# A change to a kernel

A Trainium2 kernel in raw Bass. Each change is traced through the code before it is run; then its result is given, and at the end why.

## The inputs

From the reference program:

~~~python
kernel_name = 'mk_xattn_ffn_d1_seqx_r8_d4f3e3'
~~~

The reference program's inputs, by name, type and shape:

~~~text
x: float32 [8, 56, 256]
ctx_2048: float32 [8, 1500, 256]
mask_BxS2_ik0: int32 [8, 1500]
L0_xattn_Wq: float32 [256, 256]
L0_xattn_bq: float32 [256]
L0_xattn_Wk: float32 [256, 256]
L0_xattn_bk: float32 [256]
L0_xattn_Wv: float32 [256, 256]
L0_xattn_bv: float32 [256]
L0_xattn_Wo: float32 [256, 256]
L0_xattn_bo: float32 [256]
L0_xattn_ln_gamma: float32 [256]
L0_xattn_ln_beta: float32 [256]
L0_xattn_residual_scale: float32 []
L0_ffn_gate_w: float32 [256, 64]
L0_ffn_bias: float32 [64]
L0_ffn_w_gate: float32 [64, 256, 96]
L0_ffn_w_up: float32 [64, 256, 96]
L0_ffn_w_down: float32 [64, 96, 256]
L0_ffn_ws_gate: float32 [256, 96]
L0_ffn_ws_up: float32 [256, 96]
L0_ffn_ws_down: float32 [96, 256]
~~~

## The kernel

This version passes the check below. Parts that the changes do not touch are left out, as marked.

~~~python
from contextlib import ExitStack
import concourse.bass as bass
from concourse import mybir
F32 = mybir.dt.float32
I32 = mybir.dt.int32
BF16 = mybir.dt.bfloat16
F32R = mybir.dt.float32r
ALU = mybir.AluOpType
ACT = mybir.ActivationFunctionType
AX = mybir.AxisListType
B, S, H = 8, 56, 256
NH, HD = 16, 16
T = 1500
CH = 12
PAIRS = CH // 2
TP = T // CH
TPE = TP + TP % 2
PARTS = 3
CPP = CH // PARTS
TOK = B * S
NT = 4
TT = TOK // NT
KH = 2
HPH = NH // KH
HPG = HPH // 2
GR = HPG * HD
# ... lines 27 to 36 left out
EARLY = NT - 1
LIMIT = 10000.0
# ... lines 39 to 42 left out
def build(nc, x, ctx_in, mask_in, Wq, bq, Wk, bk, Wv, bv, Wo, bo, gamma, beta, rs, gate_w, rbias,
          w_gate, w_up, w_down, ws_gate, ws_up, ws_down, out):
    with ExitStack() as st:
        def sb(name, shape, dt=F32):
            return st.enter_context(nc.sbuf_tensor(name, shape, dt))
        def sem(name):
            return st.enter_context(nc.semaphore(name))
        PS = st.enter_context(nc.psum_tensor("PS", [128, 8, 512], F32))
        ident = sb("ident", [128, 128])
        ident_b = sb("ident_b", [128, 128], BF16)
        head_mask = sb("head_mask", [128, HPG])
        before = sb("before", [TT, TT])
# ... lines 55 to 64 left out
        rs_bc = sb("rs_bc", [TT, 1])
        mask_i = sb("mask_i", [TP, B, CH], I32)
        room = sb("room", [128, PARTS * CPP * H + 3 * NH * S + 4 * NH * (HD + 1)])
        room_r = sb("room_r", [128, 2 * NT * H + 2 * NT * GE * SLOT + 4 * TOK + 8 * H], F32R)
        used = [0, 0]
        def place(parts, pattern, rounded=False, **dims):
# ... lines 71 to 75 left out
            return (room_r if rounded else room)[0:parts, at:at + size].rearrange(pattern, **dims)
# ... lines 77 to 79 left out
        p_sb = place(TP, "p (b k q) -> p b k q", b=3, k=KH, q=HPH * S)
# ... lines 81 to 89 left out
        attend = sb("attend", [TP, B, CH])
        sc_scale = sb("sc_scale", [TP, B, CH])
        sc_bias = sb("sc_bias", [TP, B, CH])
# ... lines 93 to 98 left out
        xn = sb("xn", [TT, NT, H])
        xh = sb("xh", [TT, NT, H])
        clean_a = sb("clean_a", [128, NT * H])
        clean_m = sb("clean_m", [128, NT * H], I32)
# ... lines 103 to 105 left out
        q_hi = sb("q_hi", [128, KH, TOK], F32R)
        q_lo = sb("q_lo", [128, KH, TOK], F32R)
        q_bd = place(128, "p (b l k h s) -> p b l k h s", True, b=2, l=2, k=KH, h=HPH, s=S)
# ... lines 109 to 112 left out
        o_all = sb("o_all", [128, NT, B, S])
# ... lines 114 to 116 left out
        o_tok = q_raw[0:TT].rearrange("p k t -> p (k t)")[:, 0:EARLY * NH * (HD + 1)].rearrange(
            "p (i h x) -> p i h x", i=EARLY, h=NH)
        ao = sb("ao", [TT, NT, H])
        delta = sb("delta", [TT, NT, H])
# ... lines 121 to 155 left out
        x_first_in, x_in, b_in, mask_in_s, small_in = sem("x_first_in"), sem("x_in"), sem("b_in"), sem("mask_in"), sem("small_in")
        w_in = [sem(f"w_in{w}") for w in range(4)]
        ctx_loaded = [sem(f"ctx_loaded{j}") for j in range(PARTS)]
        ew_loaded = [sem(f"ew_loaded{j}") for j in range(QUAD)]
        out_done = sem("out_done")
        pool_step, dve_step = sem("pool_step"), sem("dve_step")
        ident_ready, pads_ready, consts = sem("ident_ready"), sem("pads_ready"), sem("consts")
        var_ready, rstd_ready = sem("var_ready"), sem("rstd_ready")
        wT_psum, wT_ready, w_lo_ready = sem("wT_psum"), sem("wT_ready"), sem("w_lo_ready")
        xh_ready, xT_psum, xT_ready = sem("xh_ready"), sem("xT_psum"), sem("xT_ready")
        q_psum, q_saved, qT_ready = sem("q_psum"), sem("q_saved"), sem("qT_ready")
        q_first_ready, qbd_ready, mask_ready = sem("q_first_ready"), sem("qbd_ready"), sem("mask_ready")
        cT_psum, cT_hi_ready, cT_ready = sem("cT_psum"), sem("cT_hi_ready"), sem("cT_ready")
        k_psum, kv_psum, k_raw, k_hi_ready, kT_ready, v_ready = (sem("k_psum"), sem("kv_psum"), sem("k_raw"), sem("k_hi_ready"),
                                                         sem("kT_ready"), sem("v_ready"))
        s_psum, exp_done, p_ready, pv_done, o_saved = (sem("s_psum"), sem("exp_done"), sem("p_ready"),
# ... lines 172 to 178 stand in the diff
        xn_hi_ready, xs_ready = sem("xn_hi_ready"), sem("xs_ready")
        put_ready, putb_ready = sem("put_ready"), sem("putb_ready")
        buf_psum, buf_ready = sem("buf_psum"), sem("buf_ready")
        gu_psum, actg_ready, sw_ready, h_ready = sem("gu_psum"), sem("actg_ready"), sem("sw_ready"), sem("h_ready")
        hT_psum, hT_ready = sem("hT_psum"), sem("hT_ready")
        z_psum, z_saved, eo_ready = sem("z_psum"), sem("z_saved"), sem("eo_ready")
        combined = sem("combined")
        y_ready = sem("y_ready")
        block = st.enter_context(nc.Block())
        turned_bank = PS[:, 0, 0:KH * 2 * TP].rearrange("p (k c t) -> p k c t", k=KH, c=2)
        key_bank = PS[:, 1, 0:KH * 2 * TPE].rearrange("p (j t) -> p j t", j=KH)
        value_bank = PS[0:TP, 2, :].rearrange("p (c d) -> p c d", c=2)
        spare = PS[:, 0:3:2, :]
        first_pair = PS[:, 6:8, :]
        lower, upper = slice(0, GR), slice(GR, 2 * GR)
        def score_banks(n):
            return PS[0:TP, 3 + 2 * (n % 2):5 + 2 * (n % 2), 0:HPH * S]
        def y_bank(i):
            return PS[0:TT, i // 2, (i % 2) * H:(i % 2 + 1) * H]
        buf_banks = PS[:, 2:4, 0:2 * GE * CAP].rearrange("p k (g e s) -> p k g e s", g=2, e=GE)
        gu_bank = PS[:, 4, 0:4 * F].rearrange("p (c u f) -> p c u f", c=2, u=2)
        sw_bank = PS[:, 4, 4 * F:4 * F + 12].rearrange("p (c e w) -> p c e w", c=2, e=2)
        hT_bank = PS[0:F, 5, 0:GE * SLOT]
        def after(eng, s, value):
            if isinstance(value, int) and value <= 0:
                return
            eng.wait_ge(s, value)
        ctx_v = ctx_in.rearrange("b (p c) d -> b p c d", c=CH)
# ... lines 207 to 212 left out
        def _(sp):
            def load_ctx(b, j):
                sp.dma_start(ctx_sb[:, j], ctx_v[b, :, j * CPP:(j + 1) * CPP, :]).then_inc(ctx_loaded[j], 16)
            def load_experts(g, c):
                for u, w in enumerate((wg_v, wu_v)):
# ... lines 218 to 230 left out
            small = ((bo_bc, bo), (gamma_bc, gamma), (beta_bc, beta), (rbias_bc, rbias), (rs_bc, rs))
# ... lines 232 to 239 left out
            with sp.Fori(1, B) as b:
                for j in range(PARTS):
                    sp.wait_ge(cT_psum, b * PAIRS - PAIRS + (j + 1) * CPP // 2)
# ... lines 243 to 252 left out
        def _(pool):
            done = [0]
            def step(ins):
                done[0] += 1
                ins.then_inc(pool_step, 1)
                pool.wait_ge(pool_step, done[0])
# ... lines 259 to 264 left out
            step(nc.gpsimd.memset(head_mask[:], 1.0))
            for r, rows in enumerate((lower, upper)):
                step(nc.gpsimd.affine_select(out=head_mask[rows], in_=head_mask[rows], compare_op=ALU.is_ge, fill=0.0,
                                             base=0, pattern=[[-HD, HPG]], channel_multiplier=1))
                step(nc.gpsimd.affine_select(out=head_mask[rows], in_=head_mask[rows], compare_op=ALU.is_ge, fill=0.0,
                                             base=HD - 1, pattern=[[HD, HPG]], channel_multiplier=-1))
            nc.gpsimd.memset(v_sb[:, :, :, HD:], 1.0).then_inc(pads_ready, 1)
            def inverse_roots(i0, i1, count):
                pool.wait_ge(var_ready, count)
                nc.gpsimd.tensor_tensor(rstd[:, i0:i1], var_eps[:, i0:i1], neg_half[:, i0:i1], ALU.pow).then_inc(rstd_ready, 1)
            inverse_roots(0, 1, 1)
            pool.wait_ge(ident_ready, 1)
            nc.gpsimd.tensor_copy(ident_b[:], ident[:])
# ... lines 278 to 295 stand in the diff
            nc.gpsimd.iota(slot_no[:], pattern=[[1, SLOT]], base=0, channel_multiplier=0,
                           allow_small_or_imprecise_dtypes=True).then_inc(consts, 1)
            inverse_roots(1, NT, 2)
            pool.wait_ge(qT_ready, 2)
            pool.wait_ge(small_in, 9 * 16)
            nc.gpsimd.tensor_tensor(x_sb[:], x_sb[:], beta_bc[:].unsqueeze(1).to_broadcast([TT, NT, H]), ALU.add
                                    ).then_inc(xb_ready, 1)
# ... lines 303 to 308 stand in the diff
                pool.wait_ge(xn_hi_ready, count)
                nc.gpsimd.tensor_tensor(xn_lo[:, i0:i1], xn[:, i0:i1], xn_hi[:, i0:i1].bitcast(F32),
                                        ALU.subtract).then_inc(xs_ready, 1)
            token_rest(0, EARLY, 1)
            inverse_roots(EARLY, NT, 5)
            inverse_roots(EARLY, NT, 6)
            token_rest(EARLY, NT, 2)
            def narrow(g, c):
                pool.wait_ge(put_ready, g + 1)
                after(pool, z_psum, (g - 2) * 3 + 2)
                after(pool, gu_psum, g - 1)
                p = put[:, c % 2].bitcast(F32).rearrange("p i e s -> p i (e s)")
                nc.gpsimd.tensor_tensor(put_b[:, c % 2], p, p, ALU.mult).then_inc(putb_ready, 1)
# ... lines 322 to 327 left out
        def _(act):
# ... lines 329 to 331 left out
            act.dma_start(mask_i[:], mask_in.rearrange("b (p c) -> p b c", c=CH)).then_inc(mask_in_s, 16)
            act.wait_ge(ident_ready, 1)
            nc.scalar.activation(warm[:], ident[0:1, 0:1], ACT.Exp)
            def weight_in(w, dst):
                act.wait_ge(wT_psum, w + 1)
                nc.scalar.copy(dst, PS[:, 3 + w % 3, :].rearrange("p (k o) -> p k o", k=KH)).then_inc(wT_ready, 1)
# ... lines 338 to 341 left out
            def exp_logits(i0, i1, count):
                act.wait_ge(logit_psum, count)
                nc.scalar.activation(neg[:, i0:i1], PS[0:TT, 0, i0 * E:i1 * E].rearrange("p (i e) -> p i e", i=i1 - i0),
# ... lines 345 to 348 left out
                nc.scalar.copy(cT_hi[:, m % 2, :, :, 0:TP], turned_bank).then_inc(cT_hi_ready, 1)
            def keys_hi(n, m):
                act.wait_ge(k_raw, n + 1)
                after(act, s_psum, n * 2 - 2)
                for group, rows in enumerate((lower, upper)):
                    nc.scalar.copy(k_split[rows, m % 2, :, group], kT[rows]).then_inc(k_hi_ready, 1)
            def exps(n, b, c):
                act.wait_ge(s_psum, n + 1)
                after(act, pv_done, n - 2)
                nc.scalar.activation(p_sb[:, c % 3], score_banks(c), ACT.Exp, bias=sc_bias[:, b, c:c + 1],
                                     scale=sc_scale[:, b, c:c + 1]).then_inc(exp_done, 1)
# ... lines 360 to 369 stand in the diff
                if u == 10:
                    exp_logits(0, EARLY, 1)
            def batch(b, last, beside=nothing, before_it=0):
                for m in range(PAIRS):
                    n = b * PAIRS + m
                    exps(n * 2, b, 2 * m)
                    beside(before_it + m)
                    if m + 1 < PAIRS or not last:
                        keys_hi(n + 1, m + 1)
                    exps(n * 2 + 1, b, 2 * m + 1)
                    if m + 2 < PAIRS or not last:
# ... lines 381 to 391 left out
            batch(1, False, queries_beside, PAIRS)
# ... lines 393 to 395 left out
            batch(B - 1, True, rest_beside, PAIRS)
            def token_hi(i0, i1, count):
                act.wait_ge(xh_ready, count)
                nc.scalar.copy(xn_hi[:, i0:i1], xn[:, i0:i1]).then_inc(xn_hi_ready, 1)
            token_hi(0, EARLY, 3)
            turned_rows(EARLY, NT, spare, aoT_psum, 2, aoT_ready)
            turned_rows(EARLY, NT, spare, xT_psum, 4, xT_ready)
# ... lines 403 to 405 left out
            nc.scalar.activation(sh_g, PS[0:F, 3, 0:TOK], ACT.Silu).then_inc(shg_ready, 1)
            def group(g, c):
# ... lines 408 to 411 left out
                for p in range(2):
                    act.wait_ge(z_psum, g * 3 + p + 1)
                    nc.scalar.copy(putT[:, c % 2, p], PS[:, 6 + (3 * c + p) % 2, 0:TOK // 2].bitcast(BF16)
# ... lines 415 to 419 left out
                nc.scalar.copy(eo_hi[:, c % 2], PS[:, 6 + (3 * c + 2) % 2, :].rearrange("p (k d) -> p k d", k=2)
                               ).then_inc(z_saved, 1)
            for c in range(QUAD):
                group(c, c)
            with act.Fori(1, GROUPS // QUAD) as q:
                for c in range(QUAD):
                    group(q * QUAD + c, c)
        @block.vector
        def _(dve):
            done = [0]
            def step(ins):
                done[0] += 1
                ins.then_inc(dve_step, 1)
                dve.wait_ge(dve_step, done[0])
            def clean_bounds(dst, src, parts, cols):
                a, m = clean_a[0:parts, 0:cols], clean_m[0:parts, 0:cols]
                nc.vector.tensor_scalar(m, src, 0.0, 0.0, ALU.mult, ALU.is_equal)
                nc.vector.tensor_scalar(a, src, 0.0, LIMIT, ALU.max, ALU.min)
                step(nc.vector.tensor_scalar(dst, src, 0.0, -LIMIT, ALU.min, ALU.max))
            def clean_join(dst, src, parts, cols):
                a, m = clean_a[0:parts, 0:cols], clean_m[0:parts, 0:cols]
                step(nc.vector.tensor_tensor(dst, dst, a, ALU.add))
                step(nc.vector.copy_predicated(dst, m, src))
            def add_delta(i0, i1, count):
                for i in range(i0, i1):
                    ins = nc.vector.scalar_tensor_tensor(out=xn[:, i], in0=delta[:, i], scalar=mv[:, i, 0:1], in1=gamma_bc[:],
                                                         op0=ALU.subtract, op1=ALU.mult)
                step(ins)
                dve.wait_ge(xb_ready, 1)
                dve.wait_ge(rstd_ready, count)
                for i in range(i0, i1):
                    ins = nc.vector.scalar_tensor_tensor(out=x1[:, i], in0=xn[:, i], scalar=rstd[:, i:i + 1], in1=x_sb[:, i],
                                                         op0=ALU.mult, op1=ALU.add)
                step(ins)
            def moments(i0, i1, src):
# ... lines 455 to 460 left out
                nc.vector.tensor_scalar(var_eps[:, i0:i1], mv[:, i0:i1, 1], EPS, None, ALU.add).then_inc(var_ready, 1)
            def normalise(i0, i1, dst, src, count):
                dve.wait_ge(rstd_ready, count)
                for i in range(i0, i1):
                    ins = nc.vector.tensor_scalar(dst[:, i], src[:, i], mv[:, i, 0:1], rstd[:, i:i + 1],
                                                  ALU.subtract, ALU.mult)
# ... lines 467 to 473 left out
            normalise(0, 1, xn, x_sb, 1)
            clean_bounds(xh[:, 0], xn[:, 0], TT, H)
            clean_join(xh[:, 0], xn[:, 0], TT, H)
            nc.vector.memset(den[:], 0.0).then_inc(xh_ready, 1)
            def weight_lo(w):
                dve.wait_ge(wT_ready, w + 2)
                nc.vector.tensor_tensor(wkv_lo[:, w], PS[:, 4 + w, :].rearrange("p (k o) -> p k o", k=KH),
# ... lines 481 to 485 left out
            step(nc.vector.tensor_scalar(sc_scale[:], attend[:], 1.0 / HD ** 0.5, None, ALU.mult))
            nc.vector.tensor_scalar(sc_bias[:], attend[:], 50.0, -50.0, ALU.mult, ALU.add).then_inc(mask_ready, 1)
# ... lines 488 to 493 left out
            def keys(n, m):
                dve.wait_ge(k_psum, n + 1)
                after(dve, kT_ready, n * 2)
                nc.vector.tensor_tensor(kT[:], key_bank, bqk[:, 1].unsqueeze(2).to_broadcast([128, KH, 2 * TPE]),
                                        ALU.add).then_inc(k_raw, 1)
            def keys_lo(n, m):
                after(dve, s_psum, n * 2 - 2)
                for group, (rows, to) in enumerate(((lower, upper), (upper, lower))):
                    dve.wait_ge(k_hi_ready, n * 2 + group + 1)
                    nc.vector.tensor_tensor(k_split[to, m % 2, :, group], kT[rows], k_split[rows, m % 2, :, group].bitcast(F32),
                                            ALU.subtract).then_inc(kT_ready, 1)
            def values(n, m):
                dve.wait_ge(kv_psum, n + 1)
                after(dve, pv_done, n * 2 - 2)
                nc.vector.tensor_tensor(
                    v_pair[:, m % 2, :, :, 0:HD], value_bank.rearrange("p c (h d) -> p (c h) d", d=HD).rearrange("p (c h) d -> p c h d", c=2),
                    bv_bc[0:TP].rearrange("p (h d) -> p h d", h=NH).unsqueeze(1).to_broadcast([TP, 2, NH, HD]),
                    ALU.add).then_inc(v_ready, 1)
# ... lines 512 to 514 left out
            def sigmoids(i0, i1, count):
                n, tiles = i1 - i0, slice(i0, i1)
                dve.wait_ge(neg_ready, count)
                step(nc.vector.tensor_scalar(neg[:, tiles], neg[:, tiles], 1.0, None, ALU.add))
                step(nc.vector.reciprocal(score[:, tiles], neg[:, tiles]))
                step(nc.vector.tensor_tensor(biased[:, tiles], score[:, tiles], rbias_bc[:].unsqueeze(1).to_broadcast([TT, n, E]), ALU.add))
# ... lines 521 to 525 left out
            def pick_groups(i0, i1):
                tiles = slice(i0, i1)
                step(nc.vector.tensor_tensor(gsc[:, tiles, 0:NG], top_g[:, tiles, :, 0], top_g[:, tiles, :, 1], ALU.add))
                first_best(i0, i1, gsc, g_left, NG, TOPG)
                step(nc.vector.tensor_scalar(g_pick[:, tiles], g_left[:, tiles, 0:NG], TAKEN, None, ALU.is_equal))
                step(nc.vector.tensor_scalar(g_off[:, tiles], g_pick[:, tiles], HUGE, -HUGE, ALU.mult, ALU.add))
# ... lines 532 to 539 left out
            def route_experts(i0, i1):
                n, tiles = i1 - i0, slice(i0, i1)
                cand_g = cand[:, tiles, 0:E].rearrange("p i (k e) -> p i k e", k=NG)
                step(nc.vector.tensor_tensor(cand_g, biased[:, tiles].rearrange("p i (k e) -> p i k e", k=NG),
                                             g_pick[:, tiles].unsqueeze(3).to_broadcast([TT, n, NG, EPG]), ALU.mult))
                step(nc.vector.tensor_tensor(cand_g, cand_g, g_off[:, tiles].unsqueeze(3).to_broadcast([TT, n, NG, EPG]), ALU.add))
                first_best(i0, i1, cand, e_left, E, TOPK)
                nc.vector.tensor_scalar(pick[:, tiles], e_left[:, tiles, 0:E], TAKEN, None, ALU.is_equal).then_inc(pick_ready, 1)
            def token_weights(i0, i1, count):
# ... lines 549 to 551 left out
                step(nc.vector.tensor_tensor(wt, sc, pk, ALU.mult))
                step(nc.vector.tensor_reduce(ws, wt, AX.X, ALU.add))
                step(nc.vector.reciprocal(ws, ws))
                step(nc.vector.tensor_tensor(wt, wt, ws.unsqueeze(2).to_broadcast([TT, n, E]), ALU.mult))
                step(nc.vector.tensor_scalar(wt, wt, SCALE, None, ALU.mult))
            def weight_parts(i0, i1):
                rest, left, parts = wtok[:, i0:i1], w_rest[:, i0:i1], w3[:, i0:i1]
                for part in range(3):
                    step(nc.vector.tensor_copy(parts[:, :, :, part], rest))
                    if part < 2:
                        step(nc.vector.tensor_tensor(left, rest, parts[:, :, :, part], ALU.subtract))
                        rest = left
            def token_slots(i0, i1, count):
                dve.wait_ge(pos_psum, count)
                pos = PS[0:TT, 7 - i0 // EARLY, i0 * E:i1 * E].rearrange("p (i e) -> p i e", i=i1 - i0)
                fit, sl, pk = (t[:, i0:i1] for t in (fits, slot, pick))
                nc.vector.tensor_scalar(fit, pos, float(CAP), None, ALU.is_lt)
                step(nc.vector.tensor_scalar(sl, pos, 1.0, None, ALU.add))
                step(nc.vector.tensor_tensor(fit, fit, pk, ALU.mult))
                step(nc.vector.tensor_tensor(sl, sl, fit, ALU.mult))
                step(nc.vector.tensor_scalar(sl, sl, -1.0, None, ALU.add))
            def clean_bounds2(dst, src, parts, k, cols):
                a, m = (t[0:parts, 0:k * cols].rearrange("p (k c) -> p k c", k=k) for t in (clean_a, clean_m))
                nc.vector.tensor_scalar(m, src, 0.0, 0.0, ALU.mult, ALU.is_equal)
                nc.vector.tensor_scalar(a, src, 0.0, LIMIT, ALU.max, ALU.min)
                step(nc.vector.tensor_scalar(dst, src, 0.0, -LIMIT, ALU.min, ALU.max))
            def clean_join2(dst, src, parts, k, cols):
                a, m = (t[0:parts, 0:k * cols].rearrange("p (k c) -> p k c", k=k) for t in (clean_a, clean_m))
                step(nc.vector.tensor_tensor(dst, dst, a, ALU.add))
                step(nc.vector.copy_predicated(dst, m, src))
            def queries_saved(i0, i1, banks, count):
                dve.wait_ge(q_psum, count)
                for j in range(KH):
                    ins = nc.vector.tensor_scalar(q_raw[:, j, 0:(i1 - i0) * TT], banks[:, j, 0:(i1 - i0) * TT],
                                                  bqk[:, 0, j:j + 1], None, ALU.add).then_inc(q_saved, 1)
                dve.wait_ge(q_saved, KH * count)
            def queries_split(i0, i1):
                cols = slice(i0 * TT, i1 * TT)
                step(nc.vector.tensor_copy(q_hi[:, :, cols], qT[:, :, 0:(i1 - i0) * TT]))
                nc.vector.tensor_tensor(q_lo[:, :, cols], qT[:, :, 0:(i1 - i0) * TT], q_hi[:, :, cols].bitcast(F32),
                                        ALU.subtract).then_inc(qT_ready, 1)
            def attention_output(i0, i1, heads):
                d, r, p = (t[:, i0 * NH:i1 * NH] for t in (den, rden, psum_p))
                step(nc.vector.tensor_copy(d, heads[:, :, HD]))
                step(nc.vector.reciprocal(r, d))
                step(nc.vector.tensor_tensor(p, d, r, ALU.mult))
                step(nc.vector.scalar_tensor_tensor(out=p, in0=p, scalar=1e-8, in1=d, op0=ALU.add, op1=ALU.mult))
                step(nc.vector.reciprocal(r, p))
                nc.vector.tensor_tensor(ao[:, i0:i1].rearrange("p i (h d) -> p (i h) d", d=HD), heads[:, :, 0:HD],
                                        r.unsqueeze(2).to_broadcast([TT, (i1 - i0) * NH, HD]), ALU.mult).then_inc(ao_ready, 1)
            def delta_saved(i0, i1, count):
                dve.wait_ge(od_psum, count)
                for r in range(0, i1 - i0, 2):
                    w = min(2, i1 - i0 - r)
                    ins = nc.vector.tensor_tensor(
                        xn[:, i0 + r:i0 + r + w], spare[0:TT, r // 2, 0:w * H].rearrange("p (i d) -> p i d", i=w),
                        bo_bc[:].unsqueeze(1).to_broadcast([TT, w, H]), ALU.add).then_inc(od_saved, 1)
# ... lines 609 to 615 stand in the diff
                if u == 0:
                    dve.wait_ge(x_in, 16)
# ... lines 618 to 632 stand in the diff
                    dve.wait_ge(oT_psum, u + 1)
# ... lines 634 to 658 stand in the diff
                if u == 7:
                    moments(0, EARLY, x1)
                if u == 8:
                    normalise(0, EARLY, xn, x1, 4)
                    nc.vector.memset(den[:], 0.0).then_inc(xh_ready, 1)
                if u == 10:
# ... lines 665 to 670 stand in the diff
                    more = m + 1 < PAIRS or not last
                    clip(n * 2, 2 * m)
                    beside(before_it + m)
                    if more:
                        keys(n + 1, m + 1)
                        keys_lo(n + 1, m + 1)
                    clip(n * 2 + 1, 2 * m + 1)
                    if m + 2 < PAIRS or not last:
# ... lines 679 to 689 stand in the diff
            nc.vector.memset(PS[:, 7, 0:NT * S], 0.0)
            clean_bounds2(qT[:, :, 0:TT], q_raw[:, :, 0:TT], 128, KH, TT)
# ... lines 692 to 705 stand in the diff
            batch(0, False, queries_beside, queries_between, 0)
            batch(1, False, queries_beside, queries_between, PAIRS)
            with dve.Fori(2, B - 2) as b:
                batch(b, False)
            batch(B - 2, False, rest_beside, rest_between, 0)
            batch(B - 1, True, rest_beside, rest_between, PAIRS)
            d, n = delta[:, EARLY], xn[:, EARLY]
            dve.wait_ge(oT_psum, 3)
            attention_output(EARLY, NT, spare[0:TT, 0].rearrange("p (h x) -> p h x", x=SW))
            route_experts(0, EARLY)
            delta_saved(EARLY, NT, 2)
            dve.wait_ge(od_saved, 3)
            clean_bounds(d, n, TT, H)
            clean_join(d, n, TT, H)
            step(nc.vector.tensor_scalar(d, d, rs_bc[:, 0:1], None, ALU.mult))
            moments(EARLY, NT, delta)
            add_delta(EARLY, NT, 5)
            moments(EARLY, NT, x1)
            normalise(EARLY, NT, xn, x1, 6)
# ... lines 725 to 732 left out
            def routes(q, c):
# ... lines 734 to 736 left out
                nc.vector.tensor_tensor(
                    put[:, c % 2], slot_no[:].unsqueeze(1).unsqueeze(1).to_broadcast([TT, NT, GE, SLOT]),
                    slot[:, :, bass.ds(g * GE, GE)].unsqueeze(3).to_broadcast([TT, NT, GE, SLOT]),
                    ALU.is_equal).then_inc(put_ready, 1)
# ... lines 741 to 745 left out
            def hidden(g, c):
                dve.wait_ge(actg_ready, g + 1)
                for e in range(2):
                    r = slice(e * SLOT, (e + 1) * SLOT)
                    nc.vector.tensor_reduce(slot_w[r, c % 2], sw_bank[r, :, e, :], AX.X, ALU.add).then_inc(sw_ready, 1)
                dve.wait_ge(sw_ready, g * 2 + 2)
                after(dve, hT_psum, g - 1)
                for p in range(2):
                    nc.vector.scalar_tensor_tensor(out=h_sb[:, c % 2, p], in0=act_g[:, c % 2, p],
                                                   scalar=slot_w[:, c % 2, p:p + 1], in1=gu_bank[:, p, 1, :],
                                                   op0=ALU.mult, op1=ALU.mult).then_inc(h_ready, 1)
            def outputs_lo(g, c):
                dve.wait_ge(z_saved, g * 3 + 3)
                after(dve, combined, (g - 1) * 2)
                nc.vector.tensor_tensor(eo_lo[:, c % 2], PS[:, 6 + (3 * c + 2) % 2, :].rearrange("p (k d) -> p k d", k=2),
                                        eo_hi[:, c % 2].bitcast(F32), ALU.subtract).then_inc(eo_ready, 1)
            def quad(q, last):
                for c in range(QUAD):
                    g = q * QUAD + c
                    hidden(g, c)
                    if c % 2 == 1 and (c + 1 < QUAD or not last):
                        gathered(q, c + 1)
                        gathered(q, c + 2)
                    if c + 3 < QUAD or not last:
# ... lines 770 to 778 left out
            nc.vector.tensor_tensor(sh_h, sh_g, PS[0:F, 4, 0:TOK], ALU.mult).then_inc(shh_ready, 1)
# ... lines 780 to 787 left out
            for i in range(2):
                nc.vector.tensor_tensor(y_sb[:, 2 * i:2 * i + 2], PS[0:TT, i, :].rearrange("p (i d) -> p i d", i=2),
                                        x1[:, 2 * i:2 * i + 2], ALU.add).then_inc(y_ready, 1)
        @block.tensor
        def _(pe):
            mm, turn = nc.tensor.matmul, nc.tensor.transpose
            def turn_weight(w):
# ... lines 795 to 797 left out
                for k in range(KH):
                    for o in range(KH):
                        ins = turn(PS[:, 3 + w % 3, k * H + o * 128:k * H + o * 128 + 128],
                                   w_raw[:, w, o, k * 128:k * 128 + 128], ident[:])
                ins.then_inc(wT_psum, 1)
            def turn_rows(i0, i1, src, banks, s):
                for k in range(KH):
                    for i in range(i0, i1):
                        ins = turn(banks[:, k, (i - i0) * TT:(i - i0 + 1) * TT], src[:, i, k * 128:(k + 1) * 128],
                                   ident[0:TT, 0:TT])
                ins.then_inc(s, 1)
# ... lines 809 to 815 left out
            def turn_output(tiles):
                for r, i in enumerate(tiles):
                    for g in range(NT):
                        ins = turn(spare[0:TT, r, g * 128:(g + 1) * 128],
                                   o_all[:, g, 2 * i:2 * i + 2, :].rearrange("p b s -> p (b s)"), ident[:])
                ins.then_inc(oT_psum, 1)
            def project_output(i0, i1, count):
                pe.wait_ge(aoT_ready, KH * count)
                for i in range(i0, i1):
                    r = i - i0
                    for k in range(KH):
                        ins = mm(spare[0:TT, r // 2, (r % 2) * H:(r % 2 + 1) * H], xT[:, k, i * TT:(i + 1) * TT],
                                 wT[:, 1, k, :], start=(k == 0), stop=(k == KH - 1))
                ins.then_inc(od_psum, 1)
            def logits(i0, i1, count):
                pe.wait_ge(xT_ready, KH * count)
                for i in range(i0, i1):
                    for k in range(KH):
                        ins = mm(PS[0:TT, 0, i * E:(i + 1) * E], xT[:, k, i * TT:(i + 1) * TT], gate_sb[:, k, :],
# ... lines 835 to 846 left out
            def project_keys(n, m):
# ... lines 848 to 850 left out
                for j in range(KH):
# ... lines 852 to 854 left out
                    for t, (w, c) in enumerate(terms):
                        ins = mm(key_bank[:, j, :], w, c, start=(t == 0), stop=(t == len(terms) - 1))
                ins.then_inc(k_psum, 1)
            def project_values(n, m):
                after(pe, v_ready, n)
                for c in range(2):
# ... lines 861 to 863 left out
                    for t, (x, w) in enumerate(terms):
                        ins = mm(value_bank[:, c, :], x, w, start=(t == 0), stop=(t == len(terms) - 1))
                ins.then_inc(kv_psum, 1)
            def scores(n, c, b):
                after(pe, exp_done, n - 1)
                for j in range(KH):
                    for group in range(2):
                        heads = slice(group * HPG, (group + 1) * HPG)
                        for half in range(2):
                            ins = mm(score_banks(c)[:, j, group * HPG * S:(group + 1) * HPG * S],
                                     k_split[:, (c // 2) % 2, j, group, (c % 2) * TPE:(c % 2) * TPE + TP],
                                     q_bd[:, b % 2, half, j, heads].rearrange("p h s -> p (h s)"),
                                     start=(half == 0), stop=(half == 1))
                ins.then_inc(s_psum, 1)
            def weigh_values(n, m):
                pe.wait_ge(p_ready, n + 1)
                for h in range(NH):
                    i, g = h % NT, h // NT
                    ins = mm(PS[SW * i:SW * i + HD + 1, 7, g * S:(g + 1) * S], v_sb[:, m % 4, h, :],
                             p_sb[:, m % 3, h // HPH, (h % HPH) * S:(h % HPH + 1) * S],
                             start=(m == 0 and g == 0), stop=(m == CH - 1), skip_group_check=True)
                ins.then_inc(pv_done, 1)
# ... lines 886 to 900 stand in the diff
                    turn_output((0, 1))
# ... lines 902 to 911 stand in the diff
                    turn_rows(0, EARLY, xn, spare, xT_psum)
                if u == 10:
                    pe.wait_ge(small_in, 9 * 16)
                    logits(0, EARLY, 3)
# ... lines 916 to 933 stand in the diff
                    pe.wait_ge(kT_ready, n * 2 + 2)
                    scores(n * 2, 2 * m, b)
                    if beside is not nothing:
                        pe.wait_ge(cT_ready, min(n + 2, B * PAIRS))
                        pe.wait_ge(v_ready, n + 1)
                    beside(before_it + m)
                    if more:
# ... lines 941 to 958 stand in the diff
            pe.wait_ge(xh_ready, 1)
            turn_rows(0, 1, xh, first_pair, xT_psum)
            turned(0, 0, 0)
            queries(0, 1, first_pair, 1)
            turn_weight(2)
            pe.wait_ge(w_lo_ready, 2)
            pe.wait_ge(pads_ready, 1)
            project_keys(0, 0)
            project_values(0, 0)
            turned(1, 1, 0)
            turn_weight(3)
            pe.wait_ge(wT_ready, 4)
            batch(0, False, queries_beside, queries_saved, 0)
            batch(1, False, queries_beside, queries_saved, PAIRS)
            with pe.Fori(2, B - 2) as b:
                batch(b, False)
            batch(B - 2, False, rest_beside, rest_saved, 0)
            batch(B - 1, True, rest_beside, rest_saved, PAIRS)
# ... lines 977 to 983 stand in the diff
                for u, w in enumerate((sg_sb, su_sb)):
                    for k in range(KH):
                        ins = mm(PS[0:F, 3 + u, i0 * TT:i1 * TT], w[:, k, :], xT[:, k, i0 * TT:i1 * TT],
                                 start=(k == 0), stop=(k == KH - 1))
                ins.then_inc(sh_psum, 1)
            def positions(i0, i1, count):
                pe.wait_ge(consts, 1)
                for i in range(i0, i1):
                    for j in range(i + 1):
                        if j == i0:
                            pe.wait_ge(pick_ready, count)
                        ins = mm(PS[0:TT, 7 - i // EARLY, i * E:(i + 1) * E], before[:] if j == i else ones[:], pick[:, j, :],
# ... lines 996 to 1000 left out
            turn_rows(EARLY, NT, xn, spare, xT_psum)
# ... lines 1002 to 1004 left out
            def gather(g):
                pe.wait_ge(put_ready, g + 2)
                after(pe, buf_ready, g)
                for k in range(KH):
                    for i in range(NT):
                        for part in (xn_hi, xn_lo):
                            ins = mm(PS[:, 2 + k, 0:2 * GE * CAP], part[:, i, k:H:KH], put[:, :, i, :, 0:CAP],
# ... lines 1012 to 1029 left out
            def turn_put(g, c):
                for p in range(2):
# ... lines 1032 to 1035 left out
                    for i in range(NT):
                        ins = turn(PS[:, 6 + (3 * c + p) % 2, :].bitcast(BF16)[:, i * TT:(i + 1) * TT],
# ... lines 1038 to 1045 left out
            def down(g, c):
                pe.wait_ge(hT_ready, g + 1)
                pe.wait_ge(z_saved, g * 3 + 1)
                for e in range(GE):
                    r = SLOT * (e % 2)
                    ins = mm(PS[r:r + SLOT, 6 + (3 * c + 2) % 2, (e // 2) * H:(e // 2 + 1) * H],
# ... lines 1052 to 1054 left out
            def combine(g, c, halves=(0, 1)):
                pe.wait_ge(eo_ready, g + 1)
                for p in halves:
# ... lines 1058 to 1062 left out
            def quad(q, first, last):
                for c in range(QUAD):
# ... lines 1065 to 1067 left out
                    if c % 2 == 1 and (c + 1 < QUAD or not last):
                        gather(g + 1)
                    if c % 2 == 0 and (c > 0 or not first):
                        combine(g - 1, c + 1, (0,))
                    turn_hidden(g, c)
                    if c > 0 or not first:
# ... lines 1074 to 1091 left out
def kernel(**inputs):
# ... lines 1093 to 1103 left out
    args.append(nc.dram_tensor("out_0", (B, S, H), F32, kind="ExternalOutput").ap())
# ... lines 1105 to 1107 left out
~~~

## The check

Each version is built for the chip and then run in the instruction-level simulator with its race detector on. The run must end, and the outputs must be finite and agree with the reference within bounds. A version can fail by a data race, a semaphore race, a deadlock, NaN or inf, wrong values, a read of memory that it has not written, or a refusal by the build. The simulator fills memory that was never written with NaN and refuses most reads of bytes that still belong to an earlier tile. The race detector takes semaphore waits and drains, with what follows from them, as order. Queue order serves between TensorE's matmuls and transposes, except in the row-tile case below; on another engine it does not order a compute instruction's write after an earlier compute instruction's read, whatever the distance. It also counts as data races, when nothing orders them, two engines on one PSUM bank and 32-partition quadrant, reads included; two matmuls from different row tiles of one tiling mode into one bank and quadrant; and two Pool instructions in which different Q7 cores both read or both write the same 16 partitions, the cores being counted from each operand's start partition. A wait on an engine's compute instruction covers its earlier compute instructions. Most reads of SBUF or PSUM bytes last written under another tensor's name are refused, padding included.

## Change 1, to the kernel above

~~~diff
--- before.py
+++ after.py
@@ -172,7 +172,7 @@
                                                        sem("pv_done"), sem("o_saved"))
         oT_psum, oT_saved, ao_ready, aoT_psum, aoT_ready = (sem("oT_psum"), sem("oT_saved"), sem("ao_ready"),
                                                             sem("aoT_psum"), sem("aoT_ready"))
-        od_psum, od_saved, xb_ready = sem("od_psum"), sem("od_saved"), sem("xb_ready")
+        od_psum, od_saved, bounds_ready, xb_ready = sem("od_psum"), sem("od_saved"), sem("bounds_ready"), sem("xb_ready")
         logit_psum, neg_ready = sem("logit_psum"), sem("neg_ready")
         sh_psum, shg_ready, shh_ready = sem("sh_psum"), sem("shg_ready"), sem("shh_ready")
         pick_ready, pos_psum, w3_ready = sem("pick_ready"), sem("pos_psum"), sem("w3_ready")
@@ -278,18 +278,18 @@
             step(nc.gpsimd.memset(before[:], 1.0))
             step(nc.gpsimd.affine_select(out=before[:], in_=before[:], compare_op=ALU.is_ge, fill=0.0, base=-1,
                                          pattern=[[1, TT]], channel_multiplier=-1))
-            def place_queries(b, halves=(0, 1)):
+            def place_queries(b, halves=(0, 1), parts=4):
                 for half in halves:
                     for group, rows in enumerate((lower, upper)):
-                        for t, to in enumerate((lower, upper)):
+                        for t, to in enumerate((lower, upper)[:parts - group * 2]):
                             nc.gpsimd.tensor_tensor(
                                 q_bd[to, b % 2, half, :, group * HPG:(group + 1) * HPG],
                                 (q_hi, q_lo)[half][rows, :, bass.ds(b * S, S)].bitcast(F32).unsqueeze(2).to_broadcast([GR, KH, HPG, S]),
                                 head_mask[rows].unsqueeze(1).unsqueeze(3).to_broadcast([GR, KH, HPG, S]),
                                 ALU.mult).then_inc(qbd_ready, 1)
-                            pool.wait_ge(qbd_ready, b * 8 + half * 4 + group * 2 + t - 3)
+                            pool.wait_ge(qbd_ready, b * 8 + half * 4 + group * 2 + t - (4 if parts == 4 else 3))
             pool.wait_ge(qT_ready, 1)
-            place_queries(0, (1,))
+            place_queries(0, (1,), 3)
             place_queries(1)
             nc.gpsimd.memset(bufT[:], 0.0)
             nc.gpsimd.memset(ones[:], 1.0)
@@ -303,6 +303,11 @@
             with pool.Fori(2, B) as b:
                 pool.wait_ge(s_psum, b * CH - CH)
                 place_queries(b)
+            early_delta = xn[:, 0:EARLY].rearrange("p i d -> p (i d)")
+            pool.wait_ge(od_saved, 2)
+            nc.gpsimd.tensor_scalar(clean_a[0:TT, 0:EARLY * H], early_delta, 0.0, LIMIT, ALU.max, ALU.min).then_inc(bounds_ready, 1)
+            nc.gpsimd.tensor_scalar(delta[:, 0:EARLY].rearrange("p i d -> p (i d)"), early_delta, 0.0, -LIMIT,
+                                    ALU.min, ALU.max).then_inc(bounds_ready, 1)
             inverse_roots(0, EARLY, 3)
             inverse_roots(0, EARLY, 4)
             def token_rest(i0, i1, count):
@@ -360,10 +365,10 @@
             def nothing(u):
                 pass
             def queries_beside(u):
-                if u == 4:
+                if u == 5:
                     turned_rows(1, NT, spare, xT_psum, 2, xT_ready)
             def rest_beside(u):
-                if u == 3:
+                if u == 2:
                     turned_rows(0, EARLY, spare, aoT_psum, 1, aoT_ready)
                 if u == 9:
                     turned_rows(0, EARLY, spare, xT_psum, 3, xT_ready)
@@ -609,7 +614,7 @@
             def nothing(u):
                 pass
             def queries_beside(u):
-                if u == 5:
+                if u == 6:
                     queries_saved(1, NT, spare, 2)
             def queries_between(u):
                 later = ((flat(xh[:, 1:NT]), flat(xn[:, 1:NT])) , (qT[:, :, 0:EARLY * TT], q_raw[:, :, 0:EARLY * TT]))
@@ -618,15 +623,16 @@
                     moments(1, NT, x_sb)
                 if u == 1:
                     normalise(1, NT, xn, x_sb, 2)
+                if u == 2:
                     clean_bounds(*later[0], TT, EARLY * H)
-                if u == 2:
+                if u == 3:
                     clean_join(*later[0], TT, EARLY * H)
                     nc.vector.memset(den[:], 0.0).then_inc(xh_ready, 1)
-                if u == 5:
+                if u == 6:
                     clean_bounds2(*later[1], 128, KH, EARLY * TT)
-                if u == 6:
+                if u == 7:
                     clean_join2(*later[1], 128, KH, EARLY * TT)
-                if u == 7:
+                if u == 8:
                     queries_split(1, NT)
             def rest_beside(u):
                 if u in (0, 1):
@@ -634,25 +640,27 @@
                     for r, i in enumerate(((0, 1), (2,))[u]):
                         nc.vector.tensor_copy(o_tok[:, i], spare[0:TT, r].rearrange("p (h x) -> p h x", x=SW)[:, :, 0:HD + 1]
                                               ).then_inc(oT_saved, 1)
-                if u == 4:
+                if u == 3:
                     delta_saved(0, EARLY, 1)
                 if u == 11:
                     group_bests(0, EARLY)
             def rest_between(u):
                 d, n = flat(delta[:, 0:EARLY]), flat(xn[:, 0:EARLY])
-                if u == 1:
-                    dve.wait_ge(oT_saved, EARLY)
-                    attention_output(0, EARLY, o_tok.rearrange("p i h x -> p (i h) x"))
+                if u in (0, 1):
+                    tiles = ((0, 2), (2, EARLY))[u]
+                    dve.wait_ge(oT_saved, tiles[1])
+                    attention_output(*tiles, o_tok[:, tiles[0]:tiles[1]].rearrange("p i h x -> p (i h) x"))
                 if u == 2:
                     dve.wait_ge(small_in, 9 * 16)
                     step(nc.vector.tensor_scalar(rs_bc[:], rs_bc[:], 0.0, 0.3, ALU.max, ALU.min))
+                if u == 3:
+                    dve.wait_ge(od_saved, 2)
+                    step(nc.vector.tensor_scalar(clean_m[0:TT, 0:EARLY * H], n, 0.0, 0.0, ALU.mult, ALU.is_equal))
                 if u == 4:
-                    dve.wait_ge(od_saved, 2)
-                    clean_bounds(d, n, TT, EARLY * H)
-                    step(nc.vector.tensor_tensor(d, d, clean_a[0:TT, 0:EARLY * H], ALU.add))
+                    dve.wait_ge(bounds_ready, 2)
+                    clean_join(d, n, TT, EARLY * H)
+                    step(nc.vector.tensor_scalar(d, d, rs_bc[:, 0:1], None, ALU.mult))
                 if u == 5:
-                    step(nc.vector.copy_predicated(d, clean_m[0:TT, 0:EARLY * H], n))
-                    step(nc.vector.tensor_scalar(d, d, rs_bc[:, 0:1], None, ALU.mult))
                     moments(0, EARLY, delta)
                 if u == 6:
                     add_delta(0, EARLY, 3)
@@ -665,6 +673,10 @@
                     sigmoids(0, EARLY, 1)
                 if u == 11:
                     pick_groups(0, EARLY)
+            def save_output(b):
+                dve.wait_ge(pv_done, b * CH + CH)
+                nc.vector.tensor_copy(o_all[:, :, b, :], PS[:, 7, 0:NT * S].rearrange("p (g s) -> p g s", g=NT)
+                                      ).then_inc(o_saved, 1)
             def batch(b, last, beside=nothing, between=nothing, before_it=0):
                 for m in range(PAIRS):
                     n = b * PAIRS + m
@@ -679,11 +691,11 @@
                         context_lo(n + 2, m + 2)
                     if more:
                         values(n + 1, m + 1)
+                    if m == 0 and not (isinstance(b, int) and b == 0):
+                        save_output(b - 1)
                     between(before_it + m)
-                    if m == PAIRS - 1:
-                        dve.wait_ge(pv_done, b * CH + CH)
-                        nc.vector.tensor_copy(o_all[:, :, b, :], PS[:, 7, 0:NT * S].rearrange("p (g s) -> p g s", g=NT)
-                                              ).then_inc(o_saved, 1)
+                if last:
+                    save_output(b)
             context_lo(0, 0)
             weight_lo(1)
             queries_saved(0, 1, first_pair, 1)
@@ -692,14 +704,15 @@
             clean_join2(qT[:, :, 0:TT], q_raw[:, :, 0:TT], 128, KH, TT)
             queries_split(0, 1)
             dve.wait_ge(pads_ready, 1)
-            for group, rows in enumerate((lower, upper)):
-                for to in (lower, upper):
-                    nc.vector.tensor_tensor(
-                        q_bd[to, 0, 0, :, group * HPG:(group + 1) * HPG],
-                        q_hi[rows, :, 0:S].bitcast(F32).unsqueeze(2).to_broadcast([GR, KH, HPG, S]),
-                        head_mask[rows].unsqueeze(1).unsqueeze(3).to_broadcast([GR, KH, HPG, S]),
-                        ALU.mult).then_inc(q_first_ready, 1)
-            keys(0, 0)
+            for half, group, to in ((0, 0, lower), (0, 0, upper), (0, 1, lower), (0, 1, upper), (1, 1, upper)):
+                rows = (lower, upper)[group]
+                nc.vector.tensor_tensor(
+                    q_bd[to, 0, half, :, group * HPG:(group + 1) * HPG],
+                    (q_hi, q_lo)[half][rows, :, 0:S].bitcast(F32).unsqueeze(2).to_broadcast([GR, KH, HPG, S]),
+                    head_mask[rows].unsqueeze(1).unsqueeze(3).to_broadcast([GR, KH, HPG, S]),
+                    ALU.mult).then_inc(q_first_ready, 1)
+                if (half, group, to) == (0, 1, upper):
+                    keys(0, 0)
             keys_lo(0, 0)
             values(0, 0)
             context_lo(1, 1)
@@ -886,15 +899,15 @@
             def nothing(u):
                 pass
             def queries_beside(u):
-                if u == 4:
+                if u == 5:
                     pe.wait_ge(xh_ready, 2)
                     turn_rows(1, NT, xh, spare, xT_psum)
-                if u == 5:
+                if u == 6:
                     queries(1, NT, spare, 2)
             def queries_saved(u):
-                if u == 4:
+                if u == 5:
                     pe.wait_ge(xT_ready, KH * 2)
-                if u == 5:
+                if u == 6:
                     pe.wait_ge(q_saved, 2 * KH)
             def rest_beside(u):
                 if u == 0:
@@ -902,10 +915,10 @@
                 if u == 1:
                     pe.wait_ge(o_saved, 2 * EARLY)
                     turn_output((2,))
+                if u == 2:
+                    pe.wait_ge(ao_ready, 2)
+                    turn_rows(0, EARLY, ao, spare, aoT_psum)
                 if u == 3:
-                    pe.wait_ge(ao_ready, 1)
-                    turn_rows(0, EARLY, ao, spare, aoT_psum)
-                if u == 4:
                     project_output(0, EARLY, 1)
                 if u == 9:
                     pe.wait_ge(xh_ready, 3)
@@ -916,18 +929,19 @@
             def rest_saved(u):
                 if u in (0, 1):
                     pe.wait_ge(oT_saved, u + 2)
+                if u == 2:
+                    pe.wait_ge(aoT_ready, KH * 1)
                 if u == 3:
-                    pe.wait_ge(aoT_ready, KH * 1)
-                if u == 4:
                     pe.wait_ge(od_saved, 2)
                 if u == 9:
                     pe.wait_ge(xT_ready, KH * 3)
             def batch(b, last, beside=nothing, saved=nothing, before_it=0):
-                if isinstance(b, int) and b == 0:
-                    pe.wait_ge(q_first_ready, 4)
-                    pe.wait_ge(qbd_ready, 4)
+                first = isinstance(b, int) and b == 0
+                if first:
+                    pe.wait_ge(q_first_ready, 5)
+                    pe.wait_ge(qbd_ready, 3)
                 else:
-                    pe.wait_ge(qbd_ready, b * 8 + 4)
+                    pe.wait_ge(qbd_ready, b * 8 + 3)
                 for m in range(PAIRS):
                     n = b * PAIRS + m
                     more = m + 1 < PAIRS or not last
@@ -941,18 +955,19 @@
                         project_keys(n + 1, m + 1)
                     if m == 1:
                         after(pe, o_saved, b)
-                    if m > 0:
-                        weigh_values(n * 2 - 2, 2 * m - 2)
+                    if m > 0 or not first:
+                        weigh_values(n * 2 - 2, (2 * m - 2) % CH)
                     scores(n * 2 + 1, 2 * m + 1, b)
-                    if m > 0:
-                        weigh_values(n * 2 - 1, 2 * m - 1)
+                    if m > 0 or not first:
+                        weigh_values(n * 2 - 1, (2 * m - 1) % CH)
                     saved(before_it + m)
                     if m + 2 < PAIRS or not last:
                         turned(n + 2, (m + 2) % PAIRS, b + (m + 2) // PAIRS)
                     if more:
                         project_values(n + 1, m + 1)
-                for c in range(CH - 2, CH):
-                    weigh_values(b * CH + c, c)
+                if last:
+                    for c in range(CH - 2, CH):
+                        weigh_values(b * CH + c, c)
             pe.wait_ge(ident_ready, 1)
             turn_weight(0)
             turn_weight(1)
@@ -977,7 +992,7 @@
             pe.wait_ge(neg_ready, 1)
             pe.wait_ge(o_saved, B)
             turn_output((EARLY,))
-            pe.wait_ge(ao_ready, 2)
+            pe.wait_ge(ao_ready, 3)
             turn_rows(EARLY, NT, ao, spare, aoT_psum)
             project_output(EARLY, NT, 2)
             def shared(i0, i1):
~~~

### Trace

1. Hunks in the diff's order.
- Semaphore `bounds_ready` is added.
- Pool `place_queries` gains `parts`. The b=0 call issues 3 instructions, and the wait constant becomes 4 or 3.
- Pool computes the bounds of the early delta from `xn` into `clean_a` and `delta`.
- ACT's `turned_rows` calls move: queries 4→5, rest 3→2.
- DVE queries stages move one pair later; `attention_output` splits into tiles 0..1 and tile 2; delta cleaning moves to u=3/4.
- `save_output(b-1)` now runs in the next batch's m=0.
- DVE places five first-query blocks instead of four, with `keys(0, 0)` after the fourth.
- PE stages shift to match; the first batch waits for 5 and 3, later ones for `b * 8 + 3`; the last two value chunks move into the next batch; the final `ao_ready` wait becomes 3.

2. Pool counts. With `parts=3`, group 0 takes `[:3]`, both destinations, and group 1 takes `[:1]`, lower only. The waits are 0+4+0+0-3=1, then 2, then 3. For b=1 they run from 8-4=4 to 8+4+2+1-4=11, and b=2 starts at 12. PE waits for 3 at b=0, 11 at b=1 and 19 at b=2. These agree. The missing block (half 1, group 1, upper) is exactly the fifth DVE tuple, and `q_first_ready` reaches 5.

3. The fifth DVE block has a new operand: it reads `q_lo[upper, :, 0:S]`. Who writes it, and what orders the read? The writer is `queries_split(0, 1)` on the same engine: `nc.vector.tensor_tensor(q_lo[:, :, cols], ...).then_inc(qT_ready, 1)`. `q_hi` was written through `step`, so blocks one to four are covered. `q_lo` has no step, and DVE never waits on `qT_ready`.

4. Could another wait carry the order? After `queries_split(0, 1)` DVE executes `dve.wait_ge(pads_ready, 1)`. Pool increments `pads_ready` before its own `pool.wait_ge(qT_ready, 1)`, so it says nothing of `q_lo`. Next come four blocks that increment `q_first_ready`, which DVE does not wait on. Then `keys(0, 0)` waits `k_psum >= 1`. PE reaches `project_keys(0, 0)` after `xh_ready` 1, `queries(0, 1, ...)`, `w_lo_ready` 2 and `pads_ready` 1. On DVE `weight_lo(1)` stands before the query split. `after(dve, kT_ready, 0)` is no wait. The head of `project_keys` is left out, but no printed line on this path waits on `qT_ready` or `q_first_ready`. `keys` increments `k_raw`; its first return to DVE is `k_hi_ready` in `keys_lo(0, 0)`, after the fifth block.

5. So `q_lo` written, then read five DVE instructions later, has only queue order. The Trainium skill (VectorE: DVE Perf Modes) warns that the DRAIN does not make a same-engine read-after-write safe, and also reports that one intervening DVE op removed the stale read in its measurement. On silicon the values may therefore be right. The check's order, however, is built from semaphore waits and drains, and queue order is granted only to TensorE. By that rule the pair is unordered. Elsewhere the printed DVE code closes such pairs: `dve.wait_ge(q_saved, KH * count)`, `dve.wait_ge(sw_ready, g * 2 + 2)`, and `step`.

6. Value chunks carried over. At b=1, m=0, n=6: `weigh_values(10, 10)` and `weigh_values(11, 11)`. The slots are v 2 and 3 of 4, p 1 and 2 of 3. ACT's exps(12) writes p slot 0 after `pv_done >= 10`, reached by chunks up to 9 in batch 0. exps(13) writes slot 1 after `pv_done >= 11`; PE weighs chunk 10 before scores(13). DVE `values(7, 1)` waits for 12, met before `project_values`. No cycle.

7. Bank 7. `save_output(0)` waits `pv_done >= 12`, then raises `o_saved` to 1. PE waits `after(pe, o_saved, 1)` at m=1 before chunk 0 of batch 1 with start. Middle trip b=4: the save waits for 48 and PE waits for `o_saved` 4. Last trip b=7: save(6) at m=0, chunks 94 and 95 after the loop, save(7) at 96, then PE waits `o_saved, B`. Each read is fenced.

8. Rest stages, b=6. At u=1 PE needs `o_saved` 6; save(5) runs in DVE's m=0 after `pv_done` 72, which PE produces in m=0. `oT_saved` reaches 2 at u=0 and 3 at u=1, matching `tiles[1]`. `ao_ready` is 2 before PE's u=2, and 3 after the last tile. ACT's u=2 copy meets PE's `aoT_ready` wait at u=2; u=3 projects and DVE saves. The shifts are consistent.

9. Delta cleaning. Pool waits `od_saved` 2, which DVE raises with two instructions (r=0, 2). That wait covers earlier DVE uses of `clean_a`. DVE waits `bounds_ready` 2 before reading `clean_a` and `delta`, and before `add_delta` overwrites `xn`. Both operands are SBUF, fp32, starting at partition 0, so Pool's cores keep their own partitions. `clean_m` is stepped at u=3. Closed.

10. Query shift. `xh_ready` 2 comes after u=3, PE turns at u=5, projects at u=6, and `qT_ready` 2 comes at u=8 in batch 1. Pool then fills b=2 after `s_psum` 12. Batch 1 needs only columns 56..111, which lie in tile 0. Nothing waits in a circle.

11. Weighing. The counts, the moved saves and the Pool bounds hold. The one access without a closing line is the fifth block's read of `q_lo`, before batch 0, on every schedule. Doubt remains whether the detector lets a same-engine read follow a write at that distance, and the head of `project_keys` is unseen. The forecast is a data race on `q_lo`, with a pass as the alternative.

Verdict before the run: it fails with a data race (chance of passing: 41 in 100).

### Result

The version failed with a data race.

~~~text
RaceCondition: Single-core race (core 0)
READ(q_lo) without proper synchronization with prior op WRITE(q_lo) which is DVE instruction #29, but this READ is only synchronized with DVE instructions through #28.
Prior Instruction I-1262 : DVE TensorTensor wait:S[dve_step]>=13 out=[dt.float32r@q_lo_set:[[896, 128], [448, 2], [1, 112]]] in=[dt.float32@qT_set:[[896, 128], [448, 2], [1, 112]], dt.float32@q_hi_set:[[896, 128], [448, 2], [1, 112]]] op=AluOpType.subtract  update:S[qT_ready]++1
Current Instruction I-1270 : DVE TensorTensor out=[dt.float32r@room_r_set+509024:[[7936, 64], [448, 2], [1, 224]]] in=[dt.float32@q_lo_set+57344:[[896, 64], [448, 2], [0, 4], [1, 56]], dt.float32@head_mask_set+256:[[4, 64], [0, 2], [1, 4], [0, 56]]] op=AluOpType.mult  update:S[q_first_ready]++1
~~~

## Trying a fix

Steps 3 to 5 found it. I-1262, DVE #29, is the `q_lo` write that raises `qT_ready`; I-1270 is the fifth block's read, ordered only through #28. The repair can supply a DVE wait for `qT_ready` 1 before that block.

~~~diff
--- before.py
+++ after.py
@@ -705,4 +705,5 @@
             queries_split(0, 1)
             dve.wait_ge(pads_ready, 1)
+            dve.wait_ge(qT_ready, 1)
             for half, group, to in ((0, 0, lower), (0, 0, upper), (0, 1, lower), (0, 1, upper), (1, 1, upper)):
                 rows = (lower, upper)[group]
~~~

The wait follows the increment of `queries_split(0, 1)` on the same engine, so it cannot close a circle, and all five blocks then read finished queries. The second increment of `qT_ready` comes later in DVE order, after the wait, so no count becomes ambiguous. The remaining risk is a fault hidden later, in the carried value chunks, the moved saves or the Pool bounds; their printed waits agree, so a pass is likely. Chance of passing: 86 in 100.

The patched version passed the check.

The pass confirms that a DVE wait for `qT_ready` 1 closes the reported race and that no second fault stood behind it in the check; the patched version was not run on a chip. The patch cures the fault but orders more than it needs: the first four blocks read only `q_hi` of the queries, yet now wait for the `q_lo` write too. A wait just before the fifth block would serve.

## Why change 1 failed

The deciding rule is the check's: order comes from semaphore waits and drains, and DVE queue order does not serve a read after a write. Before the change the block was Pool's, behind `pool.wait_ge(qT_ready, 1)`, and DVE's own four blocks read only `q_hi`, whose copy goes through `step`.

On a chip stale data is unlikely. The Trainium skill (VectorE: DVE Perf Modes) measured one intervening DVE op as removing the staleness, and five stand between here. Its held-instruction model also makes the second block, whose output moves from partition 0 to 64, start only after all earlier Vector work. Not run on a chip.

The trace in hindsight. The forecast was right, by the real cause: step 3 found the pair, and steps 4 and 5 decided it. Step 5 is false in one count, "read five DVE instructions later": four blocks and the add in `keys(0, 0)` lie between, so the read is the sixth compute instruction after the write. Step 1 is loose where it moves the DVE queries stages one pair later: `normalise(1, NT, xn, x_sb, 2)` stays at u=1. Other counts hold on recount: Pool waits 1 to 3, 4 to 11 and from 12; `pv_done` 48, 72 and 96; `bounds_ready` 2. Step 4 left the head of `project_keys` open; the message shows that nothing there ordered the pair. Step 11's doubt about the detector is settled too. The patched version keeps the moved saves, carried chunks and Pool bounds, so the check accepts them.

To carry over. When a block of work moves from one engine to another, list the waits that stood before it on the old engine, and check that on the new engine each read is ordered behind the operand's last write by a wait or a drain, direct or through what follows from another wait. Outside TensorE this holds even for a write of the engine's own that was not stepped.
